# A change to a kernel

A Trainium2 kernel in raw Bass. Each change is traced through the code before it is run; then its result is given, and at the end why.

## The inputs

From the reference program:

~~~python
kernel_name = 'mk_sandwich_d4_jaxref_r4_51ba25'
~~~

The reference program's inputs, by name, type and shape:

~~~text
L0_attn_x: float32 [4, 1024, 256]
L0_attn_w_q: float32 [256, 256]
L0_attn_w_k: float32 [256, 256]
L0_attn_w_v: float32 [256, 256]
L0_attn_w_o: float32 [256, 256]
L0_ffn_W: float32 [256, 256]
L0_ffn_b: float32 [256]
L0_ffn_lora_down: float32 [4, 100]
L0_ffn_lora_up: float32 [50, 4]
L0_ffn_down_aux: float32 [100, 256]
L0_ffn_up_aux: float32 [256, 50]
L1_attn_Wq: float32 [256, 256]
L1_attn_bq: float32 [256]
L1_attn_Wk: float32 [256, 32]
L1_attn_bk: float32 [32]
L1_attn_Wv: float32 [256, 32]
L1_attn_bv: float32 [32]
L1_attn_Wo: float32 [256, 256]
L1_attn_bo: float32 [256]
L1_ffn_gate_w: float32 [256, 16]
L1_ffn_gate_b: float32 [16]
L1_ffn_shared_wg: float32 [256, 128]
L1_ffn_shared_wu: float32 [256, 128]
L1_ffn_shared_wd: float32 [128, 256]
L1_ffn_experts_wg: float32 [16, 256, 128]
L1_ffn_experts_wu: float32 [16, 256, 128]
L1_ffn_experts_wd: float32 [16, 128, 256]
L2_attn_in_proj_w: float32 [1024, 256]
L2_attn_conv_w: float32 [512, 1, 4]
L2_attn_conv_b: float32 [512]
L2_attn_x_proj_w: float32 [96, 512]
L2_attn_dt_proj_w: float32 [512, 64]
L2_attn_dt_proj_b: float32 [512]
L2_attn_A_log: float32 [512, 16]
L2_attn_D: float32 [512]
L2_attn_out_proj_w: float32 [256, 512]
L2_ffn_w1_w: float32 [1024, 256]
L2_ffn_w1_s: float32 [1024]
L2_ffn_w2_w: float32 [1024, 256]
L2_ffn_w2_s: float32 [1024]
L2_ffn_h1_w: float32 [1024, 1024]
L2_ffn_h1_s: float32 [1024]
L2_ffn_h2_w: float32 [1024, 1024]
L2_ffn_h2_s: float32 [1024]
L2_ffn_w3_w: float32 [256, 1024]
L2_ffn_w3_s: float32 [256]
L3_attn_Wq: float32 [256, 256]
L3_attn_Wk: float32 [256, 256]
L3_attn_Wv: float32 [256, 256]
L3_attn_Wo: float32 [256, 256]
L3_attn_rel_emb: float32 [32, 16]
L3_ffn_W1: float32 [1024, 256]
L3_ffn_b1: float32 [1024]
L3_ffn_W2: float32 [256, 1024]
L3_ffn_b2: float32 [256]
~~~

## The kernel

This version passes the check below. Parts that the changes do not touch are left out, as marked.

~~~python
from contextlib import ExitStack
import numpy as np
import concourse.bass as bass
from concourse import mybir
F32 = mybir.dt.float32
BF16 = mybir.dt.bfloat16
I32 = mybir.dt.int32
U32 = mybir.dt.uint32
ALU = mybir.AluOpType
ACT = mybir.ActivationFunctionType
AX = mybir.AxisListType.X
P = 128
BATCH, SEQ, D = 4, 1024, 256
TOKENS = BATCH * SEQ
TILES = TOKENS // P
KC = D // P
BT = 4
TB = BT * P
NB = TILES // BT
SEQ_TILES = SEQ // P
HEADS, HD = 16, 16
SPLIT = 6
STACK = SPLIT * HD
LN_EPS = 1e-5
def wait(eng, sem, value):
    if not isinstance(value, int) or value > 0:
        eng.wait_ge(sem, value)
# ... lines 28 to 39 left out
        self.ident = ctx.enter_context(nc.sbuf_tensor("ident", [P, P], F32))
        self.identb = ctx.enter_context(nc.sbuf_tensor("identb", [P, P], BF16))
# ... lines 42 to 44 left out
        self.psum = ctx.enter_context(nc.psum_tensor("banks", [P, 8, 512], F32))
class Scope:
    def __init__(self, nc, ctx, name):
        self.nc, self.ctx, self.name, self.sems = nc, ctx, name, []
        ctx.callback(self.release)
    def sb(self, name, shape, dt=F32):
        return self.ctx.enter_context(self.nc.sbuf_tensor(f"{self.name}_{name}", shape, dt))
    def sem(self, name):
        self.sems.append(self.nc.alloc_semaphore(f"{self.name}_{name}"))
        return self.sems[-1]
    def release(self):
        for sem in self.sems:
# ... lines 57 to 60 left out
        self.chip, self.nc = chip, chip.nc
# ... lines 62 to 87 left out
    def __init__(self, chip, s, source=None):
        self.chip, self.nc, self.source = chip, chip.nc, source
        self.rows = s.sb("pre_rows", [P, BT, D])
# ... lines 91 to 93 left out
        self.turned = s.sem("turned")
# ... lines 95 to 121 left out
    def __init__(self, chip, s, bank, source=None):
        self.chip, self.nc = chip, chip.nc
# ... lines 124 to 126 left out
        self.rows = s.sb("post_rows", [P, BT, D])
# ... lines 128 to 142 left out
        loaded, cleared = s.sem("loaded"), s.sem("cleared")
        block = ctx.enter_context(nc.Block())
        @block.sync
        def _(sp):
            sp.dma_start(chip.x[:], x_in.rearrange("(t p) d -> p t d", p=P)).then_inc(loaded, 16)
            sp.wait_ge(loaded, 16)
        @block.gpsimd
        def _(g):
            for t, fill in ((chip.ident, 0.0), (chip.identb, 0.0), (chip.ones, 1.0),
                            (chip.eps, LN_EPS), (chip.mhalf, -0.5)):
                nc.gpsimd.memset(t[:], fill)
            g.drain()
            for t in (chip.ident, chip.identb):
                nc.gpsimd.affine_select(out=t[:], in_=t[:], compare_op=ALU.not_equal, fill=1.0,
                                        base=0, pattern=[[-1, P]], channel_multiplier=1)
# ... lines 158 to 161 left out
        stored = s.sem("stored")
        block = ctx.enter_context(nc.Block())
        @block.sync
        def _(sp):
            sp.dma_start(x_out.rearrange("(t p) d -> p t d", p=P), chip.x[:]).then_inc(stored, 16)
            sp.wait_ge(stored, 16)
def projection(chip, name, weight, bias=None, source=None, lora=None):
# ... lines 169 to 174 left out
        loaded, weight_ready = s.sem("loaded"), s.sem("weight_ready")
# ... lines 176 to 185 left out
        block = ctx.enter_context(nc.Block())
        @block.sync
        def _(sp):
            sp.dma_start(w[:], weight.rearrange("(c p) n -> p c n", p=P)).then_inc(loaded, 16)
            if bias is not None:
                sp.dma_start(b[:], bias).then_inc(loaded, 16)
            if lora:
                for t, a in ((ld, down_t), (la, down_aux), (lu, up_t), (lx, up_aux_t)):
                    sp.dma_start(t[:], a).then_inc(loaded, 16)
# ... lines 195 to 234 left out
            def step(n, parity):
                if not (isinstance(n, int) and n == NB - 1):
                    pre.vector(v, n + 1)
                wait(v, projected, n + 1)
                post.vector(v, n)
            paired(v, NB, step)
        @block.gpsimd
        def _(g):
            pre.gpsimd(g, 0)
            def step(n, parity):
                if not (isinstance(n, int) and n == NB - 1):
                    pre.gpsimd(g, n + 1)
                post.gpsimd(g, n)
            paired(g, NB, step)
        @block.scalar
        def _(act):
            pre.scalar(act, 0, 0, projected, 0)
            pre.scalar(act, 1, 1, projected, 0)
            def step(n, parity):
                if not (isinstance(n, int) and n >= NB - 2):
                    pre.scalar(act, n + 2, parity, projected, n + 1)
            paired(act, NB, step)
class Parts:
# ... lines 258 to 260 left out
        self.parts = s.sb(name + "_parts", [P, 3, width], BF16)
    def vector(self, v, value, p=P):
        nc, rest, parts = self.nc, self.rest, self.parts
# ... lines 264 to 270 left out
def attention_inputs(chip, name, wq, wk, wv, scratch, v_sb, rope=None, scale=1.0):
    nc = chip.nc
    with ExitStack() as ctx:
# ... lines 274 to 277 left out
        loaded = s.sem("loaded")
# ... lines 279 to 282 left out
        stored = [s.sem("q_stored"), s.sem("k_stored")]
# ... lines 284 to 289 left out
        block = ctx.enter_context(nc.Block())
        @block.sync
        def _(sp):
# ... lines 293 to 297 left out
            def step(n, parity):
                for j in range(2):
                    wait(sp, cut[j], n + 1)
                    for part in range(3):
                        rows = scratch[j, part, :, bass.ds(n * TB, TB)]
                        for c in range(KC):
                            to = rows.rearrange("(h c e) t -> c h e t", c=KC, e=HD // KC)[c] if rope else \
                                rows[c * P:(c + 1) * P, :]
                            sp.dma_start(to, qk[j].parts[:, part, c * TB:(c + 1) * TB]).then_inc(stored[j], 16)
            paired(sp, NB, step)
            for j in range(2):
                sp.wait_ge(stored[j], 96 * NB)
# ... lines 310 to 333 left out
        def _(act):
            pre.scalar(act, 0, 0, v_done, 0)
            pre.scalar(act, 1, 1, v_done, 0)
            def step(n, parity):
                wait(act, v_done, n + 1)
                nc.scalar.copy(v_sb[:, bass.ds(n * BT, BT), :, 0:HD],
                               v_bank.rearrange("p k (h d) -> p k h d", d=HD)).then_inc(v_used, 1)
                if not (isinstance(n, int) and n >= NB - 2):
                    pre.scalar(act, n + 2, parity, v_done, n + 1)
            paired(act, NB, step)
        @block.gpsimd
        def _(g):
            nc.gpsimd.memset(v_sb[:, :, :, HD:HD + 1], 1.0)
            pre.gpsimd(g, 0)
            def step(n, parity):
                if not (isinstance(n, int) and n == NB - 1):
                    pre.gpsimd(g, n + 1)
            paired(g, NB, step)
        @block.vector
        def _(v):
# ... lines 354 to 356 left out
            def step(n, parity):
                if not (isinstance(n, int) and n == NB - 1):
                    pre.vector(v, n + 1)
                for j, done in ((0, q_done), (1, k_done)):
# ... lines 361 to 373 left out
                    else:
                        nc.vector.tensor_scalar(turned_qk[:], banks[j], scale if j == 0 else 1.0, None,
                                                ALU.mult).then_inc(used[j], 1)
                        v.drain()
                    wait(v, stored[j], n * 96)
                    qk[j].vector(v, turned_qk[:].rearrange("p c t -> p (c t)")).then_inc(cut[j], 1)
            paired(v, NB, step)
def attention_core(chip, name, scratch, v_sb, y, scale, bias=None):
    nc = chip.nc
# ... lines 383 to 417 stand in the diff
            base = (j * 3 + first) * part + batch * SEQ
            return bass.AP(tensor=scratch.tensor, offset=base + head * HD * TOKENS,
                           ap=[[stride * part, count], [TOKENS, HD], [1, SEQ]])
        @block.sync
        def _(sp):
# ... lines 423 to 429 stand in the diff
                    for g in groups:
                        sp.dma_start(stack[row:row + g[2] * HD, :], source(j, g, head, b))\
                            .then_inc(stacked[b], 16)
                        row += g[2] * HD
            def load_band(head):
                parity, at = head % 2, head * 2 * SEQ
                if not isinstance(head, int):
                    parity, at, loaded = bass.ds(sp.snap(parity), 1), sp.snap(at), sp.snap(32 * head)
                    sp.wait_ge(band_ready, loaded)
                    sp.wait_ge(band_used, loaded)
# ... lines 440 to 447 stand in the diff
                load(0, b, True)
            if bias:
                sp.wait_ge(band_ready, 32)
                load_band(1)
            for b in range(BATCH):
                load(1, b)
            with sp.Fori(2, HEADS) as head:
                if bias:
# ... lines 456 to 649 stand in the diff
            for i in range(8):
# ... lines 651 to 670 stand in the diff
    HT = hidden // P
    ROUND = 1.5 * 2 ** 23
    with ExitStack() as ctx:
        s = Scope(nc, ctx, name)
        wa, wb = s.sb("wa", [P, KC, hidden]), s.sb("wb", [P, HT, D])
        bias1, bias2 = s.sb("bias1", [P, HT]), s.sb("bias2", [1, D])
        t = s.sb("t", [P, KC * hidden])
# ... lines 678 to 680 left out
        loaded, summed, totals, ternary = s.sem("loaded"), s.sem("summed"), s.sem("totals"), s.sem("ternary")
        hid_ready, hid_used, projected = s.sem("hid_ready"), s.sem("hid_used"), s.sem("projected")
        block = ctx.enter_context(nc.Block())
        @block.sync
        def _(sp):
            sp.dma_start(wa[:], w1.rearrange("(c p) n -> p c n", p=P)).then_inc(loaded, 16)
            sp.dma_start(wb[:], w2.rearrange("(c p) n -> p c n", p=P)).then_inc(loaded, 16)
            sp.dma_start(bias1[:], b1).then_inc(loaded, 16)
            sp.dma_start(bias2[:], b2).then_inc(loaded, 16)
# ... lines 690 to 716 left out
        def _(v):
            v.wait_ge(loaded, 64)
            for i, w in enumerate((wa, wb)):
                last = nc.vector.tensor_reduce(out=sums[:, i:i + 1], in_=w[:].rearrange("p a b -> p (a b)"),
                                               axis=AX, op=ALU.add, apply_absolute_value=True)
# ... lines 722 to 740 left out
            def step(n, parity):
                if not (isinstance(n, int) and n == NB - 1):
                    pre.vector(v, n + 1)
                wait(v, projected, n + 1)
                post.vector(v, n)
            paired(v, NB, step)
        @block.gpsimd
        def _(g):
            pre.gpsimd(g, 0)
            def step(n, parity):
                if not (isinstance(n, int) and n == NB - 1):
                    pre.gpsimd(g, n + 1)
                post.gpsimd(g, n)
            paired(g, NB, step)
        @block.scalar
        def _(act):
            act.wait_ge(loaded, 64)
            pre.scalar(act, 0, 0, projected, 0)
            def step(n, parity):
                if not (isinstance(n, int) and n == NB - 1):
                    pre.scalar(act, n + 1, 1 - parity, hid_ready, n * HT)
                wait(act, projected, n)
                for j in range(HT):
                    wait(act, hid_ready, n * HT + j + 1)
                    nc.scalar.activation(h[:, j, :], chip.psum[:, 4 + j % 4, :], ACT.Gelu,
                                         bias=bias1[:, j:j + 1]).then_inc(hid_used, 1)
            paired(act, NB, step)
def gated_mlp(chip, name, w1, w2, h1, h2, w3, scales, s3):
# ... lines 769 to 771 left out
    with ExitStack() as ctx:
# ... lines 773 to 783 left out
        loaded, loaded_h = s.sem("loaded"), s.sem("loaded_h")
# ... lines 785 to 787 left out
        block = ctx.enter_context(nc.Block())
        @block.sync
        def _(sp):
            for t, a in ((wa, w1), (wb, w2)):
                sp.dma_start(t[:], a.rearrange("(c p) n -> p c n", p=P)).then_inc(loaded, 16)
            sp.dma_start(sc[:], scales).then_inc(loaded, 16)
            sp.dma_start(so[:], bass.AP(tensor=s3.tensor, offset=0, ap=[[0, P], [1, D]])).then_inc(loaded, 16)
            for t, a in ((wh[0], h1), (wh[1], h2), (wo, w3)):
                sp.dma_start(t[:], a.rearrange("(c p) n -> p c n", p=P)).then_inc(loaded_h, 16)
# ... lines 797 to 834 left out
        def _(act):
            act.wait_ge(loaded, 64)
            pre.scalar(act, 0, 0, projected, 0)
            def step(n, parity):
                for j in range(HT):
                    wait(act, pair_ready, n * HT + j + 1)
                    wait(act, pair_used, n * HT + j - 1)
                    nc.scalar.activation(gate[:, j % 2, :], chip.psum[:, 4 + 2 * (j % 2), :], ACT.Silu,
                                         scale=sc[:, 0, j:j + 1]).then_inc(gate_ready, 1)
# ... lines 844 to 878 left out
        def _(g):
            pre.gpsimd(g, 0)
            def step(n, parity):
                if not (isinstance(n, int) and n == 0):
                    post.gpsimd(g, n - 1)
                if not (isinstance(n, int) and n == NB - 1):
                    pre.gpsimd(g, n + 1)
            paired(g, NB, step)
            post.gpsimd(g, NB - 1)
# ... lines 888 to 909 left out
        loaded, loaded_w = s.sem("loaded"), s.sem("loaded_w")
# ... lines 911 to 913 left out
        block = ctx.enter_context(nc.Block())
        @block.sync
        def _(sp):
            sp.dma_start(gw[:], gate_w.rearrange("(c p) n -> p c n", p=P)).then_inc(loaded, 16)
            sp.dma_start(gb[:], gate_b).then_inc(loaded, 16)
            sp.dma_start(iota[:], bass.AP(tensor=iota_row.tensor, offset=0, ap=[[0, P], [1, experts]]))\
                .then_inc(loaded, 16)
            sp.dma_start(w[:], w_up).then_inc(loaded_w, 16)
            sp.dma_start(wo[:], wd.rearrange("e p n -> p e n")).then_inc(loaded_w, 16)
# ... lines 923 to 1033 left out
        def _(g):
            pre.gpsimd(g, 0)
            def step(n, parity):
                if not (isinstance(n, int) and n == NB - 1):
                    pre.gpsimd(g, n + 1)
                post.gpsimd(g, n)
            paired(g, NB, step)
def windowed_inputs(chip, name, w_in, b_in, k_bias, v_bias, scratch, k_scratch, v_scratch, window):
    nc = chip.nc
    KV = k_scratch.shape[1]
    half, padded, v_rows = window // 2, SEQ + window, v_scratch.shape[1]
# ... lines 1045 to 1052 left out
        loaded, zeroed = s.sem("loaded"), s.sem("zeroed")
        q_done, kv_done, q_used, k_used = s.sem("q_done"), s.sem("kv_done"), s.sem("q_used"), s.sem("k_used")
        v_ready, q_cut, k_cut = s.sem("v_ready"), s.sem("q_cut"), s.sem("k_cut")
# ... lines 1056 to 1060 left out
        block = ctx.enter_context(nc.Block())
# ... lines 1062 to 1102 left out
        def _(g):
            nc.gpsimd.memset(zeros[:], 0.0).then_inc(zeroed, 1)
            pre.gpsimd(g, 0)
            def step(n, parity):
                if not (isinstance(n, int) and n == NB - 1):
                    pre.gpsimd(g, n + 1)
            paired(g, NB, step)
# ... lines 1110 to 1139 left out
            def step(n, parity):
                wait(act, kv_done, n + 1)
                if not (isinstance(n, int) and n < 2):
                    pairs = n // 2 if isinstance(n, int) else (n - parity) // 2
                    wait(act, v_stored[parity], 16 * pairs)
                nc.scalar.copy(v_f[:, parity], v_bank).then_inc(v_ready, 1)
                if not (isinstance(n, int) and n >= NB - 2):
                    pre.scalar(act, n + 2, parity, kv_done, n + 1)
# ... lines 1148 to 1169 left out
def windowed_core(chip, name, scratch, k_scratch, v_scratch, y, window, band_mask):
    nc = chip.nc
    KV = k_scratch.shape[1]
    GROUPS = KV // HD
    PER = HEADS // GROUPS
    padded, CH = SEQ + window, v_scratch.shape[1] // P
    KEYS = P + window
# ... lines 1177 to 1179 left out
        q_st = [s.sb(f"q_st{i}", [P, SEQ], BF16) for i in range(BATCH)]
        k_st = s.sb("k_st", [P, GROUPS, BATCH, padded], BF16)
        v_sb = s.sb("v", [P, BATCH, CH, KV])
        mask = s.sb("mask", [P, KEYS], BF16)
        probs = [s.sb(f"probs{i}", [P, BT, KEYS]) for i in range(2)]
        near, rest = [s.sb(f"near{i}", [P, BT, P]) for i in range(2)], [s.sb(f"rest{i}", [P, BT, P]) for i in range(2)]
        negmax, sums, inv = s.sb("negmax", [P, 2, BT]), s.sb("sums", [P, 2, BT]), s.sb("inv", [P, BT])
        loaded = s.sem("loaded")
        stacked = [s.sem(f"stacked{i}") for i in range(BATCH)]
        scored, max_ready, exp_ready = s.sem("scored"), s.sem("max_ready"), s.sem("exp_ready")
        turned, near_ready, rest_ready = s.sem("turned"), s.sem("near_ready"), s.sem("rest_ready")
        pv_done, pv_used = s.sem("pv_done"), s.sem("pv_used")
# ... lines 1192 to 1195 left out
        block = ctx.enter_context(nc.Block())
# ... lines 1197 to 1324 left out
def selective_scan(chip, name, a):
    nc = chip.nc
    inner, states = a["log"].shape[1] * P, a["log"].shape[2]
# ... lines 1328 to 1331 left out
    with ExitStack() as ctx:
# ... lines 1333 to 1348 left out
        loaded, decay_ready, decay_exp = s.sem("loaded"), s.sem("decay_ready"), s.sem("decay_exp")
# ... lines 1350 to 1359 left out
        block = ctx.enter_context(nc.Block())
        @block.sync
        def _(sp):
            for t, src in ((w_in, a["w_in"].rearrange("(c p) n -> p c n", p=P)),
                           (w_x, a["w_x"].rearrange("(c p) n -> p c n", p=P)), (w_dt, a["w_dt"]),
                           (w_out, a["w_out"].rearrange("(c p) n -> p c n", p=P)), (taps, a["taps"]),
                           (conv_b, a["conv_b"]), (dt_b, a["dt_b"]), (skip, a["skip"]), (decay, a["log"])):
                sp.dma_start(t[:], src).then_inc(loaded, 16)
# ... lines 1368 to 1385 left out
        def _(pe):
            pe.wait_ge(loaded, 144)
            pre.tensor(pe, 0)
            def step(n, parity):
# ... lines 1390 to 1410 left out
                def spread(st):
# ... lines 1412 to 1436 left out
        def _(act):
# ... lines 1438 to 1440 left out
            def step(n, parity):
# ... lines 1442 to 1459 left out
                def copy_bc(st):
                    wait(act, bc_done, n * states + st + 1)
                    wait(act, hc_ready, n * UNITS + (st - 1) * CT)
                    nc.scalar.copy(bc[:, st % 2], chip.psum[:, 2:4, :]).then_inc(bc_ready, 1)
# ... lines 1464 to 1476 left out
        def _(v):
# ... lines 1478 to 1486 left out
            def step(n, parity):
# ... lines 1488 to 1504 left out
                nc.vector.tensor_scalar(t3[:], t2[:], 1.0, None, ALU.add).then_inc(one_ready, 1)
# ... lines 1506 to 1516 left out
                nc.vector.tensor_tensor(u[:], dt[:], xs[:], ALU.mult).then_inc(u_ready, 1)
                def scan(k):
# ... lines 1519 to 1522 left out
                    nc.vector.tensor_tensor_scan(out=h[:, k % 2], data0=da[:, k % 2], data1=dbx[:, k % 2],
                                                 initial=start, op0=ALU.mult, op1=ALU.add).then_inc(h_ready, 1)
# ... lines 1525 to 1546 left out
                nc.vector.tensor_tensor(t1[:], t1[:], zs[:], ALU.mult).then_inc(y_ready, 1)
# ... lines 1548 to 1551 left out
def build(nc, a, out):
    with ExitStack() as ctx:
        chip = Chip(nc, ctx)
        load_tokens(chip, a["x"])
        scratch = nc.dram_tensor("qk_parts", (2, 3, D, TOKENS), BF16).ap()
        if "L0_attn" in PHASES:
            with ExitStack() as own:
                y = own.enter_context(nc.sbuf_tensor("l0_y", [P, TILES, D], F32))
                with ExitStack() as inner:
                    v_sb = inner.enter_context(nc.sbuf_tensor("l0_v", [P, TILES, HEADS, HD + 1], F32))
# ... lines 1562 to 1568 left out
        if "L1_attn" in PHASES:
            window = 64
            padded = SEQ + window
            k_scratch = nc.dram_tensor("k_parts", (3, 2 * HD, BATCH, padded), BF16).ap()
            v_scratch = nc.dram_tensor("v_padded", (BATCH, -(-padded // P) * P, 2 * HD), F32).ap()
            with ExitStack() as own:
                y = own.enter_context(nc.sbuf_tensor("l1_y", [P, TILES, D], F32))
                windowed_inputs(chip, "l1q", a["l1_w"], a["l1_bq"], a["l1_bk"], a["l1_bv"], scratch,
                                k_scratch, v_scratch, window)
                windowed_core(chip, "l1s", scratch, k_scratch, v_scratch, y, window, a["l1_mask"])
                projection(chip, "l1o", a["l1_wo"], a["l1_bo"], source=y)
        if "L1_ffn" in PHASES:
            mixture(chip, "l1f", a["l1f_gate_w"], a["l1f_gate_b"], a["l1f_up"], a["l1f_wd"], a["iota"])
        if "L2_attn" in PHASES:
            selective_scan(chip, "l2s", {n[4:]: v for n, v in a.items() if n.startswith("l2s_")})
        if "L2_ffn" in PHASES:
# ... lines 1585 to 1601 stand in the diff
        store_tokens(chip, out)
def layout(i):
    t = lambda m: np.ascontiguousarray(np.asarray(m).T)
    row = lambda m: np.ascontiguousarray(np.asarray(m).reshape(1, -1))
    cols = lambda m: np.asarray(m).reshape(-1, P).T
    a = {"x": np.asarray(i["L0_attn_x"]).reshape(TOKENS, D)}
    a.update(l0f_w=t(i["L0_ffn_W"]), l0f_b=row(i["L0_ffn_b"]), l0f_down=t(i["L0_ffn_lora_down"]),
             l0f_down_aux=np.asarray(i["L0_ffn_down_aux"]), l0f_up=t(i["L0_ffn_lora_up"]),
             l0f_up_aux=t(i["L0_ffn_up_aux"]))
    halves = lambda m: np.ascontiguousarray(
        np.asarray(m).reshape(HEADS, HD // 2, 2, D).transpose(3, 2, 0, 1).reshape(D, D))
    a.update(l0_wq=halves(i["L0_attn_w_q"]), l0_wk=halves(i["L0_attn_w_k"]), l0_wv=t(i["L0_attn_w_v"]),
             l0_wo=t(i["L0_attn_w_o"]))
    angle = np.power(np.float32(10000.0), np.float32(2.0) * np.arange(HD // 2, dtype=np.float32) / np.float32(HD))
    theta = np.arange(SEQ, dtype=np.float32)[None, :] * np.tile(angle, HEADS)[:, None]
    a.update(rope_cos=np.cos(theta), rope_sin=np.sin(theta))
    a.update(l3_wq=t(i["L3_attn_Wq"]), l3_wk=t(i["L3_attn_Wk"]), l3_wv=t(i["L3_attn_Wv"]), l3_wo=t(i["L3_attn_Wo"]),
             l3_rel=np.asarray(i["L3_attn_rel_emb"]))
    a["l1_w"] = np.concatenate([np.asarray(i[f"L1_attn_W{n}"]) for n in "qkv"], axis=1)
    a.update(l1_bq=np.asarray(i["L1_attn_bq"]).reshape(-1, P).T, l1_bk=np.asarray(i["L1_attn_bk"]).reshape(-1, 1),
             l1_bv=row(i["L1_attn_bv"]), l1_wo=np.asarray(i["L1_attn_Wo"]), l1_bo=row(i["L1_attn_bo"]))
# ... lines 1623 to 1625 left out
    a.update(l2s_w_in=t(i["L2_attn_in_proj_w"]), l2s_w_x=t(i["L2_attn_x_proj_w"]), l2s_w_dt=t(i["L2_attn_dt_proj_w"]),
             l2s_w_out=t(i["L2_attn_out_proj_w"]), l2s_taps=by_channel(i["L2_attn_conv_w"]),
             l2s_conv_b=cols(i["L2_attn_conv_b"]), l2s_dt_b=cols(i["L2_attn_dt_proj_b"]),
             l2s_skip=cols(i["L2_attn_D"]), l2s_log=by_channel(i["L2_attn_A_log"]))
# ... lines 1630 to 1632 left out
    a.update(l3f_w1=t(i["L3_ffn_W1"]), l3f_b1=cols(i["L3_ffn_b1"]), l3f_w2=t(i["L3_ffn_W2"]),
             l3f_b2=row(i["L3_ffn_b2"]))
# ... lines 1635 to 1639 left out
    a.update(l1f_gate_w=np.asarray(i["L1_ffn_gate_w"]), l1f_gate_b=row(i["L1_ffn_gate_b"]),
             l1f_up=np.stack([shared(n).reshape(17, KC, P, P).transpose(2, 0, 1, 3) for n in ("wg", "wu")], axis=2),
             l1f_wd=shared("wd"),
             iota=np.arange(16, dtype=np.float32).reshape(1, -1))
    return a
def buckets(distance):
    n = np.abs(distance)
    far = 8 + (np.log(np.maximum(n, 1).astype(np.float32) / np.float32(8)) / np.float32(np.log(16.0))
# ... lines 1648 to 1660 left out
~~~

## The check

Each version is built for the chip and then run in the instruction-level simulator with its race detector on. The run must end, and the outputs must be finite and agree with the reference within bounds. A version can fail by a data race, a semaphore race, a deadlock, NaN or inf, wrong values, a read of memory that it has not written, or a refusal by the build. The simulator fills memory that was never written with NaN and refuses most reads of bytes that still belong to an earlier tile. The race detector takes semaphore waits and drains, with what follows from them, as order. Queue order serves between TensorE's matmuls and transposes, except in the row-tile case below; on another engine it does not order a compute instruction's write after an earlier compute instruction's read, whatever the distance. It also counts as data races, when nothing orders them, two engines on one PSUM bank and 32-partition quadrant, reads included; two matmuls from different row tiles of one tiling mode into one bank and quadrant; and two Pool instructions in which different Q7 cores both read or both write the same 16 partitions, the cores being counted from each operand's start partition. A wait on an engine's compute instruction covers its earlier compute instructions. Most reads of SBUF or PSUM bytes last written under another tensor's name are refused, padding included.

## Change 1, to the kernel above

~~~diff
--- before.py
+++ after.py
@@ -383,35 +383,54 @@
     items = HEADS * BATCH
     QT = SEQ_TILES
     SLOTS = BATCH
-    BW = SEQ + (QT - 1) * P
+    NEAR = 3 * P
+    KINDS = 3
     with ExitStack() as ctx:
         s = Scope(nc, ctx, name)
         q_st = [s.sb(f"q_st{i}", [P, SEQ], BF16) for i in range(SLOTS)]
         k_st = [s.sb(f"k_st{i}", [P, SEQ], BF16) for i in range(SLOTS)]
         probs = [s.sb(f"probs{i}", [P, QT, SEQ]) for i in range(2)]
+        vs = [s.sb(f"vs{i}", [P, QT, HD + 1]) for i in range(2)]
+        turned_from = s.sb("turned_from", [P, SEQ])
         negmax = s.sb("negmax", [P, QT])
         nm = s.sb("nm", [P, 2, QT], BF16)
-        rsum = s.sb("rsum", [P, QT])
-        trash = s.sb("trash", [P, SEQ], BF16) if bias else None
+        rsum = s.sb("rsum", [P, QT // 2, BATCH])
         stacked = [s.sem(f"stacked{i}") for i in range(SLOTS)]
-        ones_ready = s.sem("ones_ready")
-        stack_used = s.sem("stack_used")
+        ones_ready, oT_zeroed = s.sem("ones_ready"), s.sem("oT_zeroed")
         s1_ready, s1_used = s.sem("s1_ready"), s.sem("s1_used")
         s2_ready, s2_used = s.sem("s2_ready"), s.sem("s2_used")
         max_ready = s.sem("max_ready")
         row_turned, row_ready = s.sem("row_turned"), s.sem("row_ready")
-        pv_done, pv_used = s.sem("pv_done"), s.sem("pv_used")
+        v_ready = s.sem("v_ready")
+        pv_done, evacuated = s.sem("pv_done"), s.sem("evacuated")
+        turned, normed = s.sem("turned"), s.sem("normed")
         if bias:
-            band = chip.x[:].rearrange("p t d -> p (t d)")[:, 0:4 * BW]\
-                .rearrange("p (h j c) -> p h j c", h=2, j=2)
+            band = s.sb("band", [P, 2, 2, NEAR])
+            far = bias[2]
+            far_now = [s.sb(f"far_now{i}", [P, KINDS]) for i in range(2)]
+            parts = s.sb("parts", [P, QT, KINDS])
             band_ready = s.sem("band_ready")
             band_used = s.sem("band_used")
             biased = s.sem("biased")
-        s1 = [chip.psum[:, 2 * i:2 * i + 2, :].rearrange("p b t -> p (b t)") for i in range(2)]
-        s2 = [chip.psum[:, 4 + i, :] for i in range(2)]
+        s1 = chip.psum[:, 0:2, :].rearrange("p b t -> p (b t)")
+        s2 = [chip.psum[:, 2 + i, :] for i in range(2)]
+        outT = [chip.psum[:, 4 + i, :] for i in range(2)]
         row_bank = chip.psum[:, 6, :].bitcast(BF16)
-        out = chip.psum[:, 7, 0:QT * (HD + 1)].rearrange("p (t d) -> p t d", d=HD + 1)
+        out = chip.psum[:, 7, :].rearrange("p (t b d) -> p t b d", t=QT // 2, b=BATCH)
         block = ctx.enter_context(nc.Block())
+        def near(t):
+            first = SEQ - (t + 2) * P
+            lo = max(0, first)
+            return lo, min(SEQ, first + NEAR), lo - first
+        def pieces(t, half):
+            lo, hi = half * 512, (half + 1) * 512
+            if not bias:
+                return [(1, lo, hi)]
+            n0, n1, _ = near(t)
+            cuts = [(0, lo, min(hi, n0)), (2, max(lo, n1), hi), (1, max(lo, n0), min(hi, n1))]
+            return [c for c in cuts if c[1] < c[2]]
+        NEARS = [(t, half) for t in range(QT) for half in range(2)
+                 if any(kind == 1 for kind, _, _ in pieces(t, half))]
         def source(j, parts, head, batch):
             first, stride, count = parts
             part = D * TOKENS
@@ -423,7 +442,7 @@
             def load(head, b, first=False):
                 it = head * BATCH + b
                 if not first:
-                    wait(sp, stack_used, it - SLOTS + 1)
+                    wait(sp, s2_ready, (it - SLOTS + 1) * 2 * QT)
                 for j, stack, groups in ((0, q_st[b], ((0, 1, 3), (0, 1, 2), (0, 1, 1))),
                                          (1, k_st[b], ((0, 0, 3), (1, 0, 2), (2, 0, 1)))):
                     row = 0
@@ -440,8 +459,8 @@
                 for j in range(2):
                     rows = bias[1 - j]
                     sp.dma_start(band[:, parity, j, :],
-                                 bass.AP(tensor=rows.tensor, offset=rows.offset + at,
-                                         ap=[[1, P], [1, BW]])).then_inc(band_ready, 16)
+                                 bass.AP(tensor=rows.tensor, offset=rows.offset + SEQ - 2 * P + at,
+                                         ap=[[1, P], [1, NEAR]])).then_inc(band_ready, 16)
             if bias:
                 load_band(0)
             for b in range(BATCH):
@@ -456,194 +475,235 @@
                     load_band(head)
                 for b in range(BATCH):
                     load(head, b)
-        def columns(row, half):
+        def columns(row, lo, hi):
             if not bias:
-                return row[:, half * 512:(half + 1) * 512]
-            end = SEQ - 1 - (half + 1) * 512
-            return row[:, SEQ - 1 - half * 512:end if end >= 0 else None:-1]
+                return row[:, lo:hi]
+            end = SEQ - 1 - hi
+            return row[:, SEQ - 1 - lo:end if end >= 0 else None:-1]
         def moving(stack, rows, half):
-            return columns(stack[0:rows, :], half)
+            return columns(stack[0:rows, :], half * 512, (half + 1) * 512)
         def steps(eng, step):
-            step(-1, 3, (1,))
-            step(0, 0, (1, 2))
+            step(-2, 2, "b")
+            step(-1, 3, "ab")
+            step(0, 0, "ab2")
             for m in range(1, 5):
-                step(m, m % 4, (1, 2, 3))
+                step(m, m % 4, "ab23")
             with eng.Fori(1, items // 4 - 1) as i:
                 for m in range(1, 5):
-                    step(4 * i + m, m % 4, (1, 2, 3))
-            for m in range(items - 3, items - 1):
-                step(m, m % 4, (1, 2, 3))
-            step(items - 1, 3, (2, 3))
-            step(items, 0, (3,))
+                    step(4 * i + m, m % 4, "ab23t" if m == 1 else "ab23")
+            step(items - 3, 1, "ab23t")
+            step(items - 2, 2, "a23")
+            step(items - 1, 3, "23")
+            step(items, 0, "3")
+            step(items + 1, 1, "t")
         def head_of(it, b):
             return it // BATCH if isinstance(it, int) else (it - b) // BATCH
+        def tile(it, m, slot, passes):
+            if slot % 2 or ("b" if slot >= 8 else "a") not in passes:
+                return None
+            ahead = 2 if slot >= 8 else 1
+            return it + ahead, (m + ahead) % 4, (slot // 2 + 4) % 8
         @block.tensor
         def _(pe):
+            def pass1(item, b, t):
+                if t == 0:
+                    wait(pe, stacked[b], 96 * (head_of(item, b) + 1))
+                wait(pe, s1_used, item * QT + t)
+                for half in range(2):
+                    last = nc.tensor.matmul(s1[:, half * 512:(half + 1) * 512],
+                                            q_st[b][0:STACK, t * P:(t + 1) * P],
+                                            moving(k_st[b], STACK, half), start=True, stop=True)
+                last.then_inc(s1_ready, 1)
+            def rows(item):
+                wait(pe, max_ready, item + 1)
+                wait(pe, row_ready, item)
+                for t in range(QT):
+                    last = nc.tensor.transpose(row_bank[STACK:STACK + 2, t * P:(t + 1) * P],
+                                               nm[:, :, t], chip.identb[:])
+                last.then_inc(row_turned, 1)
+            def pass2(item, b, t, half):
+                if t == 0 and half == 0:
+                    wait(pe, row_ready, item + 1)
+                    wait(pe, ones_ready, 1)
+                wait(pe, s2_used, item * 2 * QT + 2 * t + half - 1)
+                nc.tensor.matmul(s2[half], k_st[b][0:STACK + 2, t * P:(t + 1) * P],
+                                 moving(q_st[b], STACK + 2, half), start=True, stop=True)\
+                    .then_inc(s2_ready, 1)
+            def pass3(item, b, half, kt):
+                if kt == 0:
+                    wait(pe, v_ready, item + 1)
+                    wait(pe, evacuated, item * 2 + half - 1)
+                wait(pe, s2_used, item * 2 * QT + 2 * kt + half + 1)
+                last = nc.tensor.matmul(outT[half][b * 32:b * 32 + HD + 1, :], vs[b % 2][:, kt, :],
+                                        probs[b % 2][:, kt, half * 512:(half + 1) * 512],
+                                        start=(kt == 0), stop=(kt == QT - 1))
+                if kt == QT - 1:
+                    last.then_inc(pv_done, 1)
+            def turn(head, part):
+                wait(pe, evacuated, 2 * BATCH * (head + 1))
+                wait(pe, normed, 2 * head + part)
+                for j in range(QT // 2):
+                    t = part * (QT // 2) + j
+                    last = nc.tensor.transpose(out[:, j], turned_from[:, t * P:(t + 1) * P], chip.ident[:])
+                last.then_inc(turned, 1)
             def step(it, m, passes):
-                nxt, b1, b2, b3 = it + 1, (m + 1) % 4, m, (m + 3) % 4
-                prev = it - 1
-                def pass1(t):
-                    if 1 not in passes:
-                        return
-                    if t == 0:
-                        wait(pe, stacked[b1], 96 * (head_of(nxt, b1) + 1))
-                    wait(pe, s1_used, nxt * QT + t - 1)
-                    for half in range(2):
-                        last = nc.tensor.matmul(s1[t % 2][:, half * 512:(half + 1) * 512],
-                                                q_st[b1][0:STACK, t * P:(t + 1) * P],
-                                                moving(k_st[b1], STACK, half),
-                                                start=True, stop=True)
-                    last.then_inc(s1_ready, 1)
-                def rows():
-                    if 2 not in passes:
-                        return
-                    wait(pe, max_ready, it + 1)
-                    wait(pe, row_ready, it)
-                    for t in range(QT):
-                        last = nc.tensor.transpose(row_bank[STACK:STACK + 2, t * P:(t + 1) * P],
-                                                   nm[:, :, t], chip.identb[:])
-                    last.then_inc(row_turned, 1)
-                def pass2(t):
-                    if 2 not in passes:
-                        return
-                    if t == 0:
-                        wait(pe, row_ready, it + 1)
-                        wait(pe, ones_ready, 1)
-                    for half in range(2):
-                        wait(pe, s2_used, it * 2 * QT + 2 * t + half - 1)
-                        last = nc.tensor.matmul(s2[half], k_st[b2][0:STACK + 2, t * P:(t + 1) * P],
-                                                moving(q_st[b2], STACK + 2, half),
-                                                start=True, stop=True)
-                        last.then_inc(s2_ready, 1)
-                        if t == QT - 1 and half == 1:
-                            pe.drain()
-                            pe.sem_inc(stack_used, 1)
-                def pass3(t):
-                    if 3 not in passes:
-                        return
-                    if t == 0:
-                        wait(pe, s2_used, (prev + 1) * 2 * QT)
-                        wait(pe, pv_used, prev)
-                    h = head_of(prev, b3)
-                    for kt in range(QT):
-                        last = nc.tensor.matmul(out[:, t, :],
-                                                probs[m_par(b3)][:, kt, t * P:(t + 1) * P],
-                                                v_sb[:, b3 * QT + kt, h, :],
-                                                start=(kt == 0), stop=(kt == QT - 1))
-                    if t == QT - 1:
-                        last.then_inc(pv_done, 1)
-                pass1(0)
-                pass1(1)
-                pass3(0)
-                rows()
-                pass3(1)
-                pass3(2)
-                pass2(0)
-                for t in range(2, QT):
-                    pass1(t)
-                    pass2(t - 1)
-                    if t + 1 < QT:
-                        pass3(t + 1)
-                pass2(QT - 1)
-            m_par = lambda b: b % 2
+                for slot in range(16):
+                    job = tile(it, m, slot, passes)
+                    if job:
+                        pass1(*job)
+                    if slot in (2, 6) and "t" in passes:
+                        turn(head_of(it - 2, 3), slot // 4)
+                    if slot == 11 and "a" in passes:
+                        rows(it + 1)
+                    if "3" in passes:
+                        pass3(it - 1, (m + 3) % 4, slot // 8, slot % 8)
+                    if "2" in passes:
+                        pass2(it, m, slot // 2, slot % 2)
             steps(pe, step)
         @block.vector
         def _(v):
             for i in range(SLOTS):
                 last = nc.vector.memset(k_st[i][STACK:STACK + 2, :], 1.0)
             last.then_inc(ones_ready, 1)
+            nc.vector.memset(turned_from[:], 0.0).then_inc(oT_zeroed, 1)
             if bias:
+                nc.vector.memset(parts[:], 3e38)
+                v.drain()
                 v.sem_inc(band_used, 32)
+            def band_at(item, b, j, lo, width):
+                head = head_of(item, b)
+                return band[:, head % 2 if isinstance(head, int) else bass.ds(head % 2, 1), j, lo:lo + width]
+            def maximum(item, b, t):
+                if t == 0:
+                    v.drain()
+                    if bias and b == 0:
+                        wait(v, band_ready, 32 * (head_of(item, b) + 1))
+                wait(v, s1_ready, item * QT + t + 1)
+                if not bias:
+                    nc.vector.tensor_reduce(out=negmax[:, t:t + 1], in_=s1, axis=AX, op=ALU.max,
+                                            negate=True).then_inc(s1_used, 1)
+                    return
+                lo, hi, at = near(t)
+                nc.vector.tensor_tensor(s1[:, lo:hi], s1[:, lo:hi], band_at(item, b, 0, at, hi - lo), ALU.add)
+                for kind, c0, c1 in ((0, 0, lo), (2, hi, SEQ)):
+                    if c0 < c1:
+                        nc.vector.tensor_reduce(out=parts[:, t, kind:kind + 1], in_=s1[:, c0:c1], axis=AX,
+                                                op=ALU.max, negate=True)
+                v.drain()
+                nc.vector.tensor_reduce(out=parts[:, t, 1:2], in_=s1[:, lo:hi], axis=AX, op=ALU.max,
+                                        negate=True).then_inc(s1_used, 1)
+            def add_bias(item, b, t, half):
+                for kind, c0, c1 in pieces(t, half):
+                    if kind != 1:
+                        continue
+                    part = s2[half][:, c0 - half * 512:c1 - half * 512]
+                    lo, _, at = near(t)
+                    wait(v, s2_ready, item * 2 * QT + 2 * t + half + 1)
+                    nc.vector.tensor_tensor(part, part, band_at(item, b, 1, at + c0 - lo, c1 - c0), ALU.add)\
+                        .then_inc(biased, 1)
+                if (t, half) == NEARS[-1] and b == BATCH - 1:
+                    v.drain()
+                    v.sem_inc(band_used, 32)
+            def cut_maximum(item, b):
+                v.drain()
+                if bias:
+                    head = head_of(item, b)
+                    mine = far[:, head:head + 1, :] if isinstance(head, int) else far[:, bass.ds(head, 1), :]
+                    nc.vector.tensor_tensor(parts[:], parts[:], mine.to_broadcast([P, QT, KINDS]),
+                                            ALU.subtract)
+                    v.drain()
+                    nc.vector.tensor_reduce(out=negmax[:], in_=parts[:], axis=AX, op=ALU.min)
+                    v.drain()
+                    nc.vector.memset(parts[:, 0:2, 2:3], 3e38)
+                    nc.vector.memset(parts[:, QT - 2:QT, 0:1], 3e38)
+                    wait(v, s2_used, (item - 1) * 2 * QT)
+                wait(v, row_turned, item)
+                nc.vector.tensor_copy(nm[:, 0, :], negmax[:])
+                if bias:
+                    nc.vector.tensor_copy(far_now[b % 2][:].unsqueeze(1), mine)
+                v.drain()
+                nc.vector.tensor_tensor(nm[:, 1, :], negmax[:], nm[:, 0, :], ALU.subtract)\
+                    .then_inc(max_ready, 1)
+            def copy_v(item, b):
+                h = head_of(item, b)
+                wait(v, pv_done, 2 * (item - 1))
+                nc.vector.tensor_copy(vs[b % 2][:], v_sb[:, b * QT:(b + 1) * QT, h, :]).then_inc(v_ready, 1)
+            def normalise(head, part):
+                v.drain()
+                wait(v, turned, 2 * head + part + 1)
+                nc.vector.reciprocal(rsum[:], out[:, :, :, HD])
+                v.drain()
+                rows = y[:, :, bass.ds(head * HD, HD)].rearrange("p (b t) d -> p t b d", b=BATCH)
+                nc.vector.tensor_tensor(rows[:, part * QT // 2:(part + 1) * QT // 2], out[:, :, :, 0:HD],
+                                        rsum[:].unsqueeze(3).to_broadcast([P, QT // 2, BATCH, HD]),
+                                        ALU.mult).then_inc(normed, 1)
             def step(it, m, passes):
-                nxt, b1, b3 = it + 1, (m + 1) % 4, (m + 3) % 4
-                prev = it - 1
-                def band_at(item, b, j, lo, width):
-                    head = head_of(item, b)
-                    return band[:, head % 2 if isinstance(head, int) else bass.ds(head % 2, 1), j, lo:lo + width]
-                def maximum(t):
-                    if 1 not in passes:
-                        return
-                    if bias and t == 0 and b1 == 0:
-                        wait(v, band_ready, 32 * (head_of(nxt, b1) + 1))
-                    wait(v, s1_ready, nxt * QT + t + 1)
-                    if bias:
-                        nc.vector.tensor_tensor(s1[t % 2], s1[t % 2],
-                                                band_at(nxt, b1, 0, t * P, SEQ), ALU.add)
-                        v.drain()
-                    nc.vector.tensor_reduce(out=negmax[:, t:t + 1], in_=s1[t % 2], axis=AX, op=ALU.max,
-                                            negate=True).then_inc(s1_used, 1)
-                def add_bias(t):
-                    if not bias or 2 not in passes:
-                        return
-                    for half in range(2):
-                        wait(v, s2_ready, it * 2 * QT + 2 * t + half + 1)
-                        last = nc.vector.tensor_tensor(
-                            s2[half], s2[half], band_at(it, m, 1, t * P + half * 512, 512), ALU.add)
-                        last.then_inc(biased, 1)
-                    if t == QT - 1 and m == BATCH - 1:
-                        v.drain()
-                        v.sem_inc(band_used, 32)
-                def cut_maximum():
-                    if 1 not in passes:
-                        return
-                    v.drain()
-                    nc.vector.tensor_copy(nm[:, 0, :], negmax[:])
-                    v.drain()
-                    nc.vector.tensor_tensor(nm[:, 1, :], negmax[:], nm[:, 0, :], ALU.subtract)\
-                        .then_inc(max_ready, 1)
-                def normalise():
-                    if 3 not in passes:
-                        return
-                    wait(v, pv_done, prev + 1)
-                    nc.vector.reciprocal(rsum[:], out[:, :, HD])
-                    v.drain()
-                    h = head_of(prev, b3)
-                    nc.vector.tensor_tensor(y[:, b3 * QT:(b3 + 1) * QT, bass.ds(h * HD, HD)], out[:, :, 0:HD],
-                                            rsum[:].unsqueeze(2).to_broadcast([P, QT, HD]), ALU.mult)\
-                        .then_inc(pv_used, 1)
-                v.drain()
-                maximum(0)
-                maximum(1)
-                for t in range(2, QT):
-                    add_bias(t - 2)
-                    maximum(t)
-                cut_maximum()
-                add_bias(QT - 2)
-                add_bias(QT - 1)
-                normalise()
+                for slot in range(16):
+                    if slot == 8 and "a" in passes:
+                        cut_maximum(it + 1, (m + 1) % 4)
+                    job = tile(it, m, slot, passes)
+                    if job:
+                        maximum(*job)
+                    if slot in (4, 8) and "t" in passes:
+                        normalise(head_of(it - 2, 3), slot // 8)
+                    if slot == 12 and "2" in passes:
+                        copy_v(it, m)
+                    if bias and "2" in passes:
+                        add_bias(it, m, slot // 2, slot % 2)
             steps(v, step)
         @block.scalar
         def _(act):
+            act.wait_ge(oT_zeroed, 1)
+            def exponential(item, b, t, half):
+                mine = pieces(t, half)
+                if t == 0 and half == 0:
+                    wait(act, pv_done, 2 * (item - 1))
+                if bias and (t, half) in NEARS:
+                    wait(act, biased, item * len(NEARS) + NEARS.index((t, half)) + 1)
+                else:
+                    wait(act, s2_ready, item * 2 * QT + 2 * t + half + 1)
+                for kind, c0, c1 in mine:
+                    add = {} if kind == 1 else {"bias": far_now[b % 2][:, 2 - kind:3 - kind]}
+                    last = nc.scalar.activation(columns(probs[b % 2][:, t, :], c0, c1),
+                                                s2[half][:, c0 - half * 512:c1 - half * 512],
+                                                ACT.Exp, scale=scale, **add)
+                last.then_inc(s2_used, 1)
+            def evacuate(item, b, half):
+                wait(act, pv_done, 2 * item + half + 1)
+                if b == 0:
+                    wait(act, turned, 2 * head_of(item, b))
+                nc.scalar.copy(turned_from[b * 32:b * 32 + HD + 1, half * 512:(half + 1) * 512],
+                               outT[half][b * 32:b * 32 + HD + 1, :]).then_inc(evacuated, 1)
             def step(it, m, passes):
-                if 2 not in passes:
-                    return
-                wait(act, row_turned, it + 1)
-                nc.scalar.copy(q_st[m][STACK:STACK + 2, :], row_bank[STACK:STACK + 2, :]).then_inc(row_ready, 1)
-                wait(act, pv_done, it - 1)
-                for t in range(QT):
-                    for half in range(2):
-                        wait(act, biased if bias else s2_ready, it * 2 * QT + 2 * t + half + 1)
-                        nc.scalar.activation(columns(probs[m % 2][:, t, :], half), s2[half],
-                                             ACT.Exp, scale=scale).then_inc(s2_used, 1)
+                for slot in range(16):
+                    if "2" in passes:
+                        exponential(it, m, slot // 2, slot % 2)
+                    if slot in (9, 15) and "3" in passes:
+                        evacuate(it - 1, (m + 3) % 4, slot // 10)
+                    if slot == 12 and "a" in passes:
+                        wait(act, row_turned, it + 2)
+                        nc.scalar.copy(q_st[(m + 1) % 4][STACK:STACK + 2, :], row_bank[STACK:STACK + 2, :])\
+                            .then_inc(row_ready, 1)
             steps(act, step)
-def bias_tables(chip, name, rel_emb, onehot, tables, spill):
+def bias_tables(chip, name, rel_emb, onehot, tables, far):
     nc = chip.nc
     buckets = rel_emb.shape[0]
     with ExitStack() as ctx:
         s = Scope(nc, ctx, name)
         emb, hot = s.sb("emb", [buckets, HEADS]), s.sb("hot", [buckets, 4 * SEQ])
+        ends = s.sb("ends", [buckets, 2, P])
         vals = s.sb("vals", [HEADS, 4 * SEQ])
         loaded, made, copied, stored = s.sem("loaded"), s.sem("made"), s.sem("copied"), s.sem("stored")
+        spread, far_made = s.sem("spread"), s.sem("far_made")
         block = ctx.enter_context(nc.Block())
         @block.sync
         def _(sp):
             sp.dma_start(emb[:], rel_emb).then_inc(loaded, 16)
             sp.dma_start(hot[:], onehot).then_inc(loaded, 16)
-            sp.dma_start(spill, chip.x[:]).then_inc(stored, 16)
             sp.wait_ge(copied, 1)
             sp.dma_start(tables.rearrange("j h i -> h j i"), vals[:].rearrange("h (j i) -> h j i", j=2))\
                 .then_inc(stored, 16)
-            sp.wait_ge(stored, 32)
+            sp.wait_ge(stored, 16)
         @block.tensor
         def _(pe):
             pe.wait_ge(loaded, 32)
@@ -651,20 +711,23 @@
                 last = nc.tensor.matmul(chip.psum[0:HEADS, i, :], emb[:], hot[:, i * 512:(i + 1) * 512],
                                         start=True, stop=True)
             last.then_inc(made, 1)
+            pe.wait_ge(spread, 1)
+            pe.wait_ge(copied, 1)
+            for i in range(2):
+                last = nc.tensor.matmul(chip.psum[:, i, 0:HEADS], ends[:, i, :], emb[:], start=True, stop=True)
+            last.then_inc(far_made, 1)
         @block.vector
         def _(v):
+            v.wait_ge(loaded, 32)
+            for i, at in enumerate((2 * SEQ - 2, 0)):
+                last = nc.vector.tensor_copy(ends[:, i, :], hot[:, at:at + 1].to_broadcast([buckets, P]))
+            last.then_inc(spread, 1)
+            nc.vector.memset(far[:, :, 1:2], 0.0)
             v.wait_ge(made, 1)
             nc.vector.tensor_copy(vals[:].rearrange("h (b i) -> h b i", b=8), chip.psum[0:HEADS]).then_inc(copied, 1)
-def reload_tokens(chip, name, spill):
-    nc = chip.nc
-    with ExitStack() as ctx:
-        s = Scope(nc, ctx, name)
-        loaded = s.sem("loaded")
-        block = ctx.enter_context(nc.Block())
-        @block.sync
-        def _(sp):
-            sp.dma_start(chip.x[:], spill).then_inc(loaded, 16)
-            sp.wait_ge(loaded, 16)
+            v.wait_ge(far_made, 1)
+            for i in range(2):
+                nc.vector.tensor_copy(far[:, :, 2 * i], chip.psum[:, i, 0:HEADS])
 def ternary_mlp(chip, name, w1, b1, w2, b2):
     nc = chip.nc
     hidden = w1.shape[1]
@@ -1585,17 +1648,16 @@
             gated_mlp(chip, "l2f", a["l2f_w1"], a["l2f_w2"], a["l2f_h1"], a["l2f_h2"], a["l2f_w3"],
                       a["l2f_scales"], a["l2f_s3"])
         if "L3_attn" in PHASES:
-            spill = nc.dram_tensor("tokens", (P, TILES, D), F32).ap()
             tables = nc.dram_tensor("bias_tables", (2, HEADS, 2 * SEQ), F32).ap()
             with ExitStack() as own:
                 y = own.enter_context(nc.sbuf_tensor("l3_y", [P, TILES, D], F32))
                 with ExitStack() as inner:
                     v_sb = inner.enter_context(nc.sbuf_tensor("l3_v", [P, TILES, HEADS, HD + 1], F32))
+                    far = inner.enter_context(nc.sbuf_tensor("l3_far", [P, HEADS, 3], F32))
                     attention_inputs(chip, "l3q", a["l3_wq"], a["l3_wk"], a["l3_wv"], scratch, v_sb,
                                      scale=HD ** -0.5)
-                    bias_tables(chip, "l3b", a["l3_rel"], a["onehot"], tables, spill)
-                    attention_core(chip, "l3s", scratch, v_sb, y, 1.0, bias=(tables[0], tables[1]))
-                    reload_tokens(chip, "l3r", spill)
+                    bias_tables(chip, "l3b", a["l3_rel"], a["onehot"], tables, far)
+                    attention_core(chip, "l3s", scratch, v_sb, y, 1.0, bias=(tables[0], tables[1], far))
                 projection(chip, "l3o", a["l3_wo"], source=y)
         if "L3_ffn" in PHASES:
             ternary_mlp(chip, "l3f", a["l3f_w1"], a["l3f_b1"], a["l3f_w2"], a["l3f_b2"])
~~~

### Trace

**Step 1. The hunks in order.**
- Setup: adds `vs`, `turned_from`, `parts`, `far_now` and a `band` of its own. Drops `trash` and `stack_used`. New PSUM map: `s1` banks 0-1, `s2` 2-3, `outT` 4-5, `row_bank` 6, `out` 7.
- `near`, `pieces`, `NEARS`: split columns into near and far.
- `load`: waits on `s2_ready`. `load_band`: loads 384 columns from offset `SEQ - 2 * P`.
- `columns(row, lo, hi)`, `steps`, `tile`: new schedule of 16 slots with passes a, b, 2, 3, t.
- PE: pass3 now gives the transposed output by halves; `turn` transposes it back.
- Vector: near bias, `cut_maximum`, `copy_v`, `normalise`.
- ACT: `exponential` by pieces, `evacuate`, row copy.
- `bias_tables`: makes `far`; the spill and `reload_tokens` go. `build` follows.

**Step 2. Near columns and tables.** `first = SEQ - (t + 2) * P` gives t=0: 768..1024, at 0; t=3: 384..768; t=7: 0..256, at 128. Band column c-first at partition p is table entry 768+p+c-1024+128t+256 = p+128t+c, the same entry the old band gave. Far columns are at least 129 away. `far[0]` comes from hot column 2046 and `far[2]` from column 0; pass 2 uses `2 - kind`, which swaps them, as it must since rows are keys there. The bucket function is partly left out; with the printed log(16) scale, distances of 128 and more saturate.

**Step 3. `parts`.** Kind 0 is absent for t=6,7 and kind 2 for t=0,1. The memset of 3e38 covers these, and `cut_maximum` restores them. Each write follows a drain: subtract, drain, reduce, drain, memset. `far_now[b % 2]` is rewritten after `s2_used` reaches (item-1)*16, so item-2's exponentials are finished. `nm` waits `row_turned >= item`. These close.

**Step 4. `s1`, `s2` and bias counts.** `pass1` waits `s1_used >= item*8+t`, which is every earlier tile. In `maximum` the far reductions are drained before the reduction that signals. `pass2` needs index item*16+2t+half-2 used, hence count item*16+2t+half-1, which matches. `NEARS` has ten entries: (0,1),(1,1),(2,1),(3,0),(3,1),(4,0),(4,1),(5,0),(6,0),(7,0). ACT waits `item * len(NEARS) + index + 1` on the biased ones, so Vector and ACT never meet in a bank. `band_used` gets 32 at the start and 32 per head after (7,0) of b=3; head 2 waits for 64, so head 0 has finished.

**Step 5. Loads.** `wait(sp, s2_ready, (it - SLOTS + 1) * 2 * QT)` means all sixteen pass2 matmuls of item it-4 have completed. The increment sits on the matmul itself, which the Trainium skill calls a true completion signal. The removed `stack_used` leaves no wait behind.

**Step 6. `outT`, `turned_from`, `out`.** Item b writes quadrant b, 17 partitions; start clears only that bank and quadrant, as the skill's PSUM page says. `pass3` waits `evacuated >= 2*item+half-1`, so the same half of the previous item has been copied. `turn` at step 5 waits `evacuated >= 8` for head 0. ACT, at b=0 of head h, waits `turned >= 2h` before overwriting `turned_from`. `out` is rewritten only after `normed` reaches 2*head+part. The rows no copy fills are zeroed by the memset under `oT_zeroed`. All closed.

**Step 7. Deadlock.** In step 5 PE turns part 0 at slot 2, Vector normalises at slot 4, PE turns part 1 at slot 6, Vector normalises at slot 8. `rows` at PE slot 11 needs `max_ready` from Vector slot 8; ACT's row copy is at slot 12. Evacuations at slots 9 and 15 follow pass3's ends at slots 7 and 15. In the tail, step 65 turns head 15 after evacuations in step 64. No cycle appears.

**Step 8. Does pass3's wait cover the probabilities it reads?** PE: `wait(pe, s2_used, item * 2 * QT + 2 * kt + half + 1)`, then it reads `probs[b % 2][:, kt, half * 512:(half + 1) * 512]`. ACT writes `columns(probs[b % 2][:, t, :], c0, c1)`. Without bias the halves agree. With bias, `columns` reverses: s2 half 1, c 512..1024, goes to `row[:, 511:None:-1]`, which is columns 511..0. So pass3 half 0 reads what exponential half 1 wrote, while its wait counts only half 0. Half 0 of tile kt needs count item*16+2kt+2 and waits for one less.

**Step 9. Does another PE wait supply it?** Middle trip, item 20 in step 21: step 20's last pass2 had waited for count 20*16+14, so exponentials of kt 0 to 6 are covered. For kt=7 half 0 at slot 7, pass2 of item 21 at slot 1 waited `s2_used >= 21*16`, which covers (7,1). Closed for every item that has a successor.

**Step 10. The last item.** Item 63 runs pass3 in `step(items, 0, "3")`, with no pass2. Counts: pass2 (7,1) of step 63 waited 63*16+14 = 1022. In step 64, half 0, kt=7 waits 1008+14+0+1 = 1023, reached by exponential (7,0). Exponential (7,1), the 1024th, writes `probs[1][:, 7, 0:512]`: its only piece is kind 2, c 512..1024. Other waits before that matmul: `v_ready >= 64`, a Vector copy at slot 12 of step 63, which comes before add_bias (7,0) and waits on nothing from that exponential; and `evacuated >= 125`, item 62 half 0, issued by ACT at slot 9, before exponential slot 15. `evacuated >= 126`, which would cover it, is asked only by half 1. So nothing orders ACT's write of columns 0..511 of tile 7 against PE's read. In time the exponential probably ends first, since seven matmuls come before, but that is no wait.

**Step 11. Remaining places.** `bias_tables` reuses banks 0-1 after `copied` and reads `ends` after `spread`; `far` is fully written before its block ends. `copy_v` waits `pv_done >= 2*(item-1)`, freeing `vs[b % 2]`. `normalise` uses three free dimensions per operand, with one PSUM tensor. The new buffers add about 11 KiB beside 178 KiB of large ones; the left-out allocations prevent an exact total.

**Step 12. Weighing.** One fault stands: in the biased call (L3), item 63, pass3 half 0, kt=7 reads `probs[1]` one `s2_used` short. It follows from the waits on every schedule, and values would likely still be right, so the expected failure is a race report on `probs`. The remaining doubt is whether the detector credits an increment that has already arrived beyond the waited value.

Verdict before the run: it fails with a data race (chance of passing: 14 in 100).

### Result

The version failed with a data race.

~~~text
RaceCondition: Single-core race (core 0)
WRITE(l3s_probs1) without proper synchronization with prior op READ(l3s_probs1) which is PE instruction #15534, but this WRITE is only synchronized with PE instructions through #15526.
Prior Instruction I-25178 :  PE Matmult wait:S[l3s_s2_used]>=1023 out=[dt.float32@banks_set+395264:[[4096, 17], [1, 512]]] in=[dt.float32@l3s_probs1_set+7168:[[8192, 128], [1, 512]], dt.float32@l3s_vs1_set+119:[[136, 128], [1, 17]]] start_tensor_calc=False stop_tensor_calc=True tile_size=(128, 32) tile_position=(0, 96)  update:S[l3s_pv_done]++1
Current Instruction I-27319 : ACT Activation wait:S[l3s_s2_ready]>=1024 out=[dt.float32@l3s_probs1_set+7679:[[8192, 128], [-1, 512]]] in=[dt.float32@banks_set+1536:[[4096, 128], [1, 512]], dt.float32@l3s_far_now1_set:[[3, 128], [1, 1]], 1, 0] func=ActivationFunctionType.Exp  update:S[l3s_s2_used]++1
~~~

## Trying a fix

Step 10 found this. The matmul's `l3s_s2_used` >=1023 admits it after exponential (7,0), yet it reads `l3s_probs1` from 7168. The Activation writing from 7679 with step -1 makes the 1024th increment. In `pass3`, `half + 1` ignores the reversal and must become 2.

~~~diff
--- before.py
+++ after.py
@@ -534,5 +534,5 @@
                     wait(pe, v_ready, item + 1)
                     wait(pe, evacuated, item * 2 + half - 1)
-                wait(pe, s2_used, item * 2 * QT + 2 * kt + half + 1)
+                wait(pe, s2_used, item * 2 * QT + 2 * kt + 2)
                 last = nc.tensor.matmul(outT[half][b * 32:b * 32 + HD + 1, :], vs[b % 2][:, kt, :],
                                         probs[b % 2][:, kt, half * 512:(half + 1) * 512],
~~~

Both exponentials of tile kt now precede each `pass3` matmul that reads it, so the last item waits for 1024 and the reversed write is covered. ACT issues all sixteen exponentials of an item in the step before its `pass3`, and their inputs need nothing later from PE, so no cycle arises. The reported race came near the end of the core, leaving mainly the last turn, the projection, the MLP and the values as unseen risk. Chance of passing: 88 in 100.

The patched version passed the check.

The pass confirms that the longer wait closes the reported race and that no fault hidden behind it fails this check; the patched version was not run on a chip. It cures the fault: the added count is the missing order. In the call without bias, where the halves already agreed, half 0 now waits for one exponential more than it needs; for every item but the last, earlier `pass2` waits already ask for that count. The printed lines show no second place to mend.

## Why change 1 failed

Where the producer is on another engine and no barrier lies between them, the consumer's wait, or an earlier wait on its queue, has to cover the last producer that writes bytes the consumer reads, whatever half that producer is named after. The rule comes from the code and the message; the Trainium skill's architecture page says that engines synchronize only through semaphores, so a chip could read stale probabilities too (not run). Before the change, `pass3` waited for `(prev + 1) * 2 * QT` at its first tile, all sixteen exponentials of the item, so the reversal did not matter.

The trace in hindsight. Steps 8 to 10 decided it. Step 10's "In time the exponential probably ends first" is false for the simulated run: there the matmul's read came before the write. Step 12's "values would likely still be right" leaned on that and is not supported. Step 12's doubt about the detector crediting an increment that has already arrived was not tested: here the read came first, so the 1024th increment had not arrived. Steps 2 and 11 rested partly on left-out lines, the bucket function and the space total; the pass of the patched version settles both for the simulator.

To carry over. When a wait is narrowed to one half of a tile, check that the producer's half and the consumer's half name the same columns after any reversal, and check the last item, where the next item's waits no longer cover the gap.
